# A change to a kernel

A Trainium2 kernel in Tile for eight cores. Each change is traced through the code before it is run; then its result is given, and at the end why.

## The inputs

From the reference program:

~~~python
kernel_name = 'mk_prb_d1_jaxref_r4_d49618'
~~~

The reference program's inputs, by name, type and shape, before any split over the cores:

~~~text
L0_attn_x: bfloat16 [8, 1024, 256]
L0_attn_W_in: bfloat16 [256, 512]
L0_attn_b_in: bfloat16 [512]
L0_attn_conv_w: bfloat16 [256, 1, 4]
L0_attn_conv_b: bfloat16 [256]
L0_attn_W_bc: bfloat16 [256, 32]
L0_attn_b_bc: bfloat16 [32]
L0_attn_W_dt: bfloat16 [256, 256]
L0_attn_b_dt: bfloat16 [256]
L0_attn_A_log: bfloat16 [256, 16]
L0_attn_D: bfloat16 [256]
L0_attn_W_out: bfloat16 [256, 256]
L0_attn_b_out: bfloat16 [256]
L0_attn_ln_g: bfloat16 [256]
L0_attn_ln_b: bfloat16 [256]
L0_ffn_gate_w: bfloat16 [256, 8]
L0_ffn_w1: bfloat16 [8, 256, 512]
L0_ffn_b1: bfloat16 [8, 512]
L0_ffn_ln1_g: bfloat16 [8, 512]
L0_ffn_ln1_b: bfloat16 [8, 512]
L0_ffn_w2: bfloat16 [8, 512, 256]
L0_ffn_b2: bfloat16 [8, 256]
L0_ffn_ln_g: bfloat16 [256]
L0_ffn_ln_b: bfloat16 [256]
~~~

## The kernel

This version passes the check below.

~~~python
from concourse import bass, mybir
from concourse.masks import make_identity
BF = mybir.dt.bfloat16
F32 = mybir.dt.float32
I32 = mybir.dt.int32
U32 = mybir.dt.uint32
ALU = mybir.AluOpType
ACT = mybir.ActivationFunctionType
AX = mybir.AxisListType
ENG = mybir.EngineType
EPS = 1e-5
NT = 8
NS = 23
BATCHES = [list(range(0, 6)), list(range(6, 12)), list(range(12, 18)), list(range(18, 23))]
LOOK = 12
def input_shard_spec():
    e8 = ("core_a", "core_b", "hbm")
    return {"L0_attn_x": (e8, None, None), "L0_ffn_w1": (e8, None, None), "L0_ffn_w2": (e8, None, None)}
def sync_dep(tc, a, b):
    tc.add_manual_dep(a.ins, b.ins.name, mybir.DependencyInfo(mybir.DependencyClass.Sync, mybir.DependencyReason.DATA), reason="dram rows")
def kernel(tc, ins, outs):
    nc = tc.nc
    V, S, G, T = nc.vector, nc.scalar, nc.gpsimd, nc.tensor
    dma = nc.sync.dma_start
    i_ = lambda n: ins["L0_" + n]
    with (
        tc.sbuf_pool(name="const", bufs=1) as cp,
        tc.sbuf_pool(name="work", bufs=1) as wp,
        tc.psum_pool(name="psum", bufs=1) as pp,
        tc.tile_pool(name="dram", bufs=1, space=bass.MemoryType.DRAM) as dp,
        tc.manual_schedule(engines={ENG.Activation, ENG.PE, ENG.DVE, ENG.Pool}),
    ):
        banks = [pp.tile([128, 512], F32, name=f"bank{i}") for i in range(4)]
        turn = [0]
        def view(b, off, shape, dt):
            n = 1
            for d in shape[1:]:
                n *= d
            cols = n if dt == F32 else n // 2
            a = banks[b][:, off:off + cols]
            if dt != F32:
                a = a.bitcast(dt)
            if len(shape) == 3:
                a = a.rearrange("p (a b) -> p a b", a=shape[1])
            elif len(shape) == 4:
                a = a.rearrange("p (a b c) -> p a b c", a=shape[1], b=shape[2])
            return a
        def pm(shape, dt, name):
            turn[0] += 1
            return view(turn[0] % 4, 0, shape, dt)
        halves = [0]
        def ph2(shape, dt):
            halves[0] += 1
            h = halves[0] % 8
            return view(h // 2, 256 * (h % 2), shape, dt)
        def spin(n):
            for _ in range(n):
                T.matmul(banks[0][:], fill[:, 0:128], fill[:], start=True, stop=True)
        ident = cp.tile([128, 128], BF, name="ident")
        make_identity(nc, ident[:])
        eps_c = cp.tile([128, 1], F32, name="eps_c")
        V.memset(eps_c[:], EPS)
        ones = cp.tile([128, 128], BF, name="ones")
        V.memset(ones[:], 1.0)
        fill = cp.tile([128, 512], BF, name="fill")
        V.memset(fill[:], 0.0)
        spin(13)
        x_sb = cp.tile([128, NT, 256], BF, name="x_sb", tag="x_sb")
        xv = i_("attn_x")[0].rearrange("(k p) d -> p k d", p=128)
        w_in = cp.tile([128, 2, 512], BF, name="w_in")
        dma(out=x_sb[:, 0:2, :], in_=xv[:, 0:2, :])
        dma(out=x_sb[:, 2:4, :], in_=xv[:, 2:4, :])
        cw = cp.tile([128, 2, 4], BF, name="cw")
        dma(out=cw[:], in_=i_("attn_conv_w")[:, 0, :].rearrange("(k p) j -> p k j", p=128))
        dma(out=w_in[:], in_=i_("attn_W_in")[:, :].rearrange("(k p) o -> p k o", p=128))
        a_log = cp.tile([128, 2, 16], BF, name="a_log")
        dma(out=a_log[:], in_=i_("attn_A_log")[:, :].rearrange("(k p) n -> p k n", p=128))
        cv = cp.tile([128, 10], BF, name="cv")
        for nm, a, b in (("attn_b_in", 0, 4), ("attn_conv_b", 4, 6), ("attn_b_dt", 6, 8), ("attn_D", 8, 10)):
            dma(out=cv[:, a:b], in_=i_(nm)[:].rearrange("(k p) -> p k", p=128))
        wraw = cp.tile([128, 4096], BF, name="wraw", tag="wraw")
        w1o = wraw[:, 0:1024].rearrange("p (k h) -> p k h", k=2)
        dma(out=w1o, in_=i_("ffn_w1")[0].rearrange("(k p) h -> p k h", p=128))
        dma(out=x_sb[:, 4:8, :], in_=xv[:, 4:8, :])
        w2o = wraw[:, 1024:2048].rearrange("p (k d) -> p k d", k=4)
        dma(out=w2o, in_=i_("ffn_w2")[0].rearrange("(k p) d -> p k d", p=128))
        w_bc = cp.tile([128, 2, 32], BF, name="w_bc")
        dma(out=w_bc[:], in_=i_("attn_W_bc")[:, :].rearrange("(k p) o -> p k o", p=128))
        w_dt = cp.tile([128, 2, 256], BF, name="w_dt")
        dma(out=w_dt[:], in_=i_("attn_W_dt")[:, :].rearrange("(k p) o -> p k o", p=128))
        gate_w = cp.tile([128, 2, 8], BF, name="gate_w")
        dma(out=gate_w[:], in_=i_("ffn_gate_w")[:, :].rearrange("(k p) o -> p k o", p=128))
        b_bcc = cp.tile([16, 1], BF, name="b_bcc")
        dma(out=b_bcc[:], in_=i_("attn_b_bc")[16:32].unsqueeze(1))
        b_bcr = cp.tile([128, 32], BF, name="b_bcr")
        V.memset(b_bcr[:], 0.0)
        dma(out=b_bcr[0:1, :], in_=i_("attn_b_bc")[:].unsqueeze(0))
        pid = nc.sync.partition_id()
        gown = cp.tile([128, 512], BF, name="gown")
        dma(out=gown[:], in_=i_("ffn_ln1_g")[bass.ds(pid, 1), :].rearrange("o h -> (o h)").partition_broadcast(128))
        b1row = cp.tile([128, 512], BF, name="b1row")
        dma(out=b1row[:], in_=i_("ffn_b1")[bass.ds(pid, 1), :].rearrange("o h -> (o h)").partition_broadcast(128))
        b1col = cp.tile([128, 4], BF, name="b1col")
        dma(out=b1col[:], in_=i_("ffn_b1")[bass.ds(pid, 1), :].rearrange("o (j p) -> p (o j)", p=128))
        zt = cp.tile([128, 256], BF, name="zt")
        V.memset(zt[:], 0.0)
        xs_d = dp.tile([NS * 128, 256], BF, name="xs_d")
        ys_d = dp.tile([NS * 128, 256], BF, name="ys_d")
        dma(out=xs_d[:, :].rearrange("(j p) d -> p j d", p=128), in_=zt[:].unsqueeze(1).to_broadcast([128, NS, 256]))
        b1_d = dp.tile([8, 2, 512], BF, name="b1_d")
        b1e = cp.tile([8, 512], BF, name="b1e")
        dma(out=b1e[:], in_=i_("ffn_b1")[:, :])
        g1e = cp.tile([8, 512], BF, name="g1e")
        dma(out=g1e[:], in_=i_("ffn_ln1_g")[:, :])
        l1e = cp.tile([8, 512], BF, name="l1e")
        dma(out=l1e[:], in_=i_("ffn_ln1_b")[:, :])
        dma(out=b1_d[:, 1, :], in_=l1e[:])
        brow = [cp.tile([128, 512], BF, name=f"brow{q}") for q in range(3)]
        for t in brow:
            G.memset(t[:], 0.0)
        b2e = cp.tile([128, 256], BF, name="b2e")
        V.memset(b2e[:], 0.0)
        b_outr = cp.tile([128, 256], BF, name="b_outr")
        V.memset(b_outr[:], 0.0)
        cwf = cp.tile([128, 2, 4], F32, name="cwf")
        G.tensor_copy(cwf[:], cw[:])
        dconv = cp.tile([128, 2, 4, 128], BF, name="dconv")
        for h in range(2):
            for j in range(4):
                G.tensor_scalar(dconv[:, h, j, :], ident[:], cwf[:, h, j:j + 1], None, op0=ALU.mult)
        cvf = cp.tile([128, 10], F32, name="cvf")
        G.tensor_copy(cvf[:], cv[:])
        b_in, conv_b, b_dt, dvec = cvf[:, 0:4], cvf[:, 4:6], cvf[:, 6:8], cvf[:, 8:10]
        b_bccf = cp.tile([16, 1], F32, name="b_bccf")
        G.tensor_copy(b_bccf[:], b_bcc[:])
        xs = cp.tile([128, 2, 1027], BF, name="xs", tag="xs")
        V.memset(xs[:, :, 0:3], 0.0)
        mhalf = cp.tile([128, 8], F32, name="mhalf")
        V.memset(mhalf[:], -0.5)
        e2s = [cp.tile([128, 128], BF, name=f"e2_{i}") for i in range(6)]
        for e2 in e2s:
            V.memset(e2[:], 0.0)
            V.memset(e2[:, 0:1], 1.0)
        mv = cp.tile([128, NT, 2], F32, name="mv")
        xn = cp.tile([128, NT, 256], BF, name="xn")
        xnT = cp.tile([128, 2, 1024], BF, name="xnT", tag="xnT")
        rstd0 = cp.tile([128, NT], F32, name="rstd0")
        sts = {}
        def ln_stats(k):
            sts[k] = wp.tile([128, 6], F32, name="st", bufs=4)
            V.bn_stats(sts[k][:], x_sb[:, k, :])
        def ln_aggr(k):
            V.bn_aggr(mv[:, k, :], sts[k][:])
        def ln_sqrt(c):
            S.activation(rstd0[:, c * 4:c * 4 + 4], mv[:, c * 4:c * 4 + 4, 1], ACT.Sqrt, bias=eps_c[:])
        def ln_pow(c):
            r = rstd0[:, c * 4:c * 4 + 4]
            G.tensor_scalar(r, mv[:, c * 4:c * 4 + 4, 1], EPS, None, op0=ALU.add)
            G.tensor_tensor(r, r, mhalf[:, 0:4], op=ALU.pow)
        def ln_apply(c):
            for k in range(c * 4, c * 4 + 4):
                V.tensor_scalar(xn[:, k, :], x_sb[:, k, :], mv[:, k, 0:1], rstd0[:, k:k + 1], op0=ALU.subtract, op1=ALU.mult)
        def x_trans(c, kp, act):
            pt = pm([128, 2, 2, 128], BF, "pt")
            for kk in range(2):
                k = c * 4 + kp * 2 + kk
                for h in range(2):
                    T.transpose(pt[:, h, kk, :], xn[:, k, h * 128:(h + 1) * 128], ident[:])
            k0 = c * 4 + kp * 2
            o, p = xnT[:, :, k0 * 128:(k0 + 2) * 128], pt[:].rearrange("p h k t -> p h (k t)")
            S.activation(o, p, ACT.Identity) if act else V.tensor_copy(o, p)
        CS = [slice(0, 512), slice(512, 1024)]
        gate = cp.tile([128, 2, 1024], BF, name="gate")
        xc = cp.tile([128, 2, 1024], BF, name="xc")
        dt = cp.tile([128, 2, 1024], BF, name="dt")
        u = cp.tile([128, 2, 1024], BF, name="u", tag="u")
        uT = cp.tile([128, NT, 256], BF, name="uT")
        btok = cp.tile([128, NT, 16], F32, name="btok")
        cT = cp.tile([16, 1024], BF, name="cT")
        c_d = dp.tile([16, 1024], BF, name="c_d")
        cbc = {}
        def in_proj(c, o):
            p = pm([128, 512], F32, "pin")
            for k in range(2):
                T.matmul(p[:], w_in[:, k, o * 128:(o + 1) * 128], xnT[:, k, CS[c]], start=k == 0, stop=k == 1)
            return p
        def ssm_in(c, h, act):
            p = in_proj(c, h)
            o = xs[:, h, 3 + c * 512:3 + (c + 1) * 512]
            if act:
                S.activation(o, p[:], ACT.Identity, bias=b_in[:, h:h + 1])
            else:
                V.tensor_scalar(o, p[:], b_in[:, h:h + 1], None, op0=ALU.add)
        def conv(c, h):
            p = pm([128, 512], F32, "pcv")
            for j in range(4):
                T.matmul(p[:], dconv[:, h, j, :], xs[:, h, c * 512 + j:c * 512 + j + 512], start=j == 0, stop=j == 3)
            S.activation(xc[:, h, CS[c]], p[:], ACT.Silu, bias=conv_b[:, h:h + 1])
        def gate_in(c, o):
            p = in_proj(c, 2 + o)
            S.activation(gate[:, o, CS[c]], p[:], ACT.Silu, bias=b_in[:, 2 + o:3 + o])
        def c_proj(c, act):
            sl = CS[c]
            p = pm([128, 512], F32, "pct")
            for k in range(2):
                T.matmul(p[:16, :], w_bc[:, k, 16:32], xc[:, k, sl], start=k == 0, stop=k == 1)
            if act:
                S.activation(cT[:, sl], p[:16, :], ACT.Identity, bias=b_bccf[:, 0:1])
            else:
                V.tensor_scalar(cT[:, sl], p[:16, :], b_bccf[:, 0:1], None, op0=ALU.add)
            dma(out=c_d[:, sl], in_=cT[:, sl])
        def c_bcast(c, q):
            t = wp.tile([128, 4, 512], BF, name="cbc", bufs=4)
            dma(out=t[:], in_=c_d[q * 4:q * 4 + 4, CS[c]].partition_broadcast(128))
            cbc[c, q] = t
        def b_proj(c):
            pb = pm([128, 4, 16], F32, "pb")
            for k in range(4):
                tk = slice(c * 512 + k * 128, c * 512 + (k + 1) * 128)
                for kk in range(2):
                    T.matmul(pb[:, k, :], xc[:, kk, tk], w_bc[:, kk, 0:16], start=kk == 0, stop=False)
                T.matmul(pb[:, k, :], ones[:], b_bcr[:, 0:16], start=False, stop=True)
            V.tensor_copy(btok[:, c * 4:c * 4 + 4, :], pb[:])
        def dt_proj(c, h):
            sl = CS[c]
            p = pm([128, 512], F32, "pdt")
            for k in range(2):
                T.matmul(p[:], w_dt[:, k, h * 128:(h + 1) * 128], xc[:, k, sl], start=k == 0, stop=k == 1)
            S.activation(dt[:, h, sl], p[:], ACT.Softplus, bias=b_dt[:, h:h + 1])
        def u_mul(c, h):
            V.tensor_tensor(u[:, h, CS[c]], dt[:, h, CS[c]], xc[:, h, CS[c]], op=ALU.mult)
        def u_trans(c, kp, act):
            pt = pm([128, 2, 2, 128], BF, "ptu")
            for h in range(2):
                for kk in range(2):
                    k = c * 4 + kp * 2 + kk
                    T.transpose(pt[:, kk, h, :], u[:, h, k * 128:(k + 1) * 128], ident[:])
            k0 = c * 4 + kp * 2
            o, p = uT[:, k0:k0 + 2, :], pt[:].rearrange("p k h t -> p k (h t)")
            S.activation(o, p, ACT.Identity) if act else V.tensor_copy(o, p)
        lst = cp.tile([128, 128], BF, name="lst")
        iota8 = cp.tile([128, 8], F32, name="iota8")
        iotas = cp.tile([1, NS], F32, name="iotas")
        dD = cp.tile([128, 2, 128], BF, name="dD")
        def consts():
            G.affine_select(out=lst[:], in_=ones[:], compare_op=ALU.is_gt, fill=0.0, base=0, pattern=[[1, 128]], channel_multiplier=-1)
            G.iota(iota8[:], [[1, 8]], base=0, channel_multiplier=0, allow_small_or_imprecise_dtypes=True)
            G.iota(iotas[:], [[1, NS]], base=0, channel_multiplier=0, allow_small_or_imprecise_dtypes=True)
        w_out = cp.tile([128, 2, 256], BF, name="w_out")
        def bcast(name, n):
            t = cp.tile([128, n], BF, name="bc_" + name)
            dma(out=t[:], in_=i_(name)[:].partition_broadcast(128))
            return t
        late = {}
        def late_loads():
            dma(out=b2e[:8, :], in_=i_("ffn_b2")[:, :])
            dma(out=w_out[:], in_=i_("attn_W_out")[:, :].rearrange("(k p) o -> p k o", p=128))
            dma(out=b_outr[0:1, :], in_=i_("attn_b_out")[:].unsqueeze(0))
            for n in ("attn_ln_g", "attn_ln_b", "ffn_ln_g", "ffn_ln_b"):
                late[n] = bcast(n, 256)
        def expert_biases():
            b1s = cp.tile([8, 2], F32, name="b1s")
            b2s = b1s
            V.tensor_reduce(b1s[:, 0:1], b1e[:], axis=AX.X, op=ALU.add)
            V.tensor_scalar(b1s[:, 0:1], b1s[:, 0:1], 1.0 / 512, None, op0=ALU.mult)
            V.tensor_scalar(b1e[:], b1e[:], b1s[:, 0:1], None, op0=ALU.subtract)
            V.tensor_reduce(b2s[:, 1:2], b2e[:8], axis=AX.X, op=ALU.add)
            V.tensor_scalar(b2s[:, 1:2], b2s[:, 1:2], 1.0 / 256, None, op0=ALU.mult)
            V.tensor_scalar(b2e[:8], b2e[:8], b2s[:, 1:2], None, op0=ALU.subtract)
            V.tensor_tensor(g1e[:], g1e[:], b1e[:], op=ALU.mult)
            dma(out=b1_d[:, 0, :], in_=g1e[:])
        def out_weights():
            wos = cp.tile([128, 2], F32, name="wos")
            V.tensor_reduce(wos[:], w_out[:], axis=AX.X, op=ALU.add)
            V.tensor_scalar(wos[:], wos[:], 1.0 / 256, None, op0=ALU.mult)
            for k in range(2):
                V.tensor_scalar(w_out[:, k, :], w_out[:, k, :], wos[:, k:k + 1], None, op0=ALU.subtract)
            bos = cp.tile([1, 1], F32, name="bos")
            V.tensor_reduce(bos[:], b_outr[0:1, :], axis=AX.X, op=ALU.add)
            V.tensor_scalar(bos[:], bos[:], 1.0 / 256, None, op0=ALU.mult)
            V.tensor_scalar(b_outr[0:1, :], b_outr[0:1, :], bos[:, 0:1], None, op0=ALU.subtract)
        xb = x_sb
        def residual():
            beb = cp.tile([128, 256], BF, name="beb")
            V.tensor_tensor(beb[:], late["attn_ln_b"][:], late["ffn_ln_b"][:], op=ALU.add)
            V.tensor_tensor(xb[:], x_sb[:], beb[:].unsqueeze(1).to_broadcast([128, NT, 256]), op=ALU.add)
        m8 = cp.tile([128, NT, 8], F32, name="m8")
        ix = cp.tile([128, NT, 8], U32, name="ix")
        ixf = cp.tile([128, NT, 2], F32, name="ixf")
        oh = cp.tile([128, NT * 2, 8], F32, name="oh")
        ohv = oh[:].rearrange("p (k s) e -> p k s e", s=2)
        mask = cp.tile([128, 9, 8], BF, name="mask")
        mf = mask[:].rearrange("p k e -> p (k e)")
        cum = cp.tile([128, 9, 8], F32, name="cum")
        pr = cp.tile([128, NT, 2, 8], F32, name="pr")
        pos = cp.tile([128, NT, 2], U32, name="pos")
        eti = cp.tile([1, NS], I32, name="eti")
        wts = cp.tile([128, NT, 2], F32, name="wts")
        combb = cp.tile([128, NT, 8], BF, name="combb")
        combT = cp.tile([128, NT, 128], BF, name="combT")
        def route_top():
            V.memset(mask[:, 8, :], 0.0)
            for k in range(NT):
                V.max(m8[:, k, :], lg[:, k, :])
            for k in range(NT):
                V.max_index(ix[:, k, :], m8[:, k, :], lg[:, k, :])
        def route_mask():
            V.tensor_copy(ixf[:], ix[:, :, 0:2])
            V.tensor_tensor(oh[:], iota8[:].unsqueeze(1).to_broadcast([128, NT * 2, 8]), ixf[:].rearrange("p k s -> p (k s)").unsqueeze(2).to_broadcast([128, NT * 2, 8]), op=ALU.is_equal)
            V.tensor_tensor(mask[:, 0:8, :], ohv[:, :, 0, :], ohv[:, :, 1, :], op=ALU.add)
        def route_count():
            pc = pm([128, 9, 8], F32, "pc")
            pcf = pc[:].rearrange("p k e -> p (k e)")
            T.matmul(pcf, lst[:], mf, start=True, stop=False, skip_group_check=True)
            for s in range(1, 9):
                T.matmul(pcf[:, s * 8:72], ones[:], mf[:, 0:72 - s * 8], start=False, stop=s == 8, skip_group_check=True)
            V.tensor_copy(cum[:], pc[:])
        def route_pos():
            ti = cp.tile([128, 8], I32, name="ti")
            V.tensor_scalar(ti[:], cum[:, 8, :], 127.0, None, op0=ALU.add)
            V.tensor_scalar(ti[:], ti[:], 7, None, op0=ALU.logical_shift_right)
            tf = cp.tile([128, 8], F32, name="tf")
            V.tensor_copy(tf[:], ti[:])
            one8 = cp.tile([128, 8], F32, name="one8")
            V.memset(one8[:], 1.0)
            tinc = cp.tile([128, 8], F32, name="tinc")
            V.tensor_tensor_scan(tinc[:], one8[:], tf[:], 0.0, op0=ALU.mult, op1=ALU.add)
            base = cp.tile([128, 8], F32, name="base")
            V.tensor_tensor(base[:], tinc[:], tf[:], op=ALU.subtract)
            V.tensor_scalar(base[:], base[:], 128.0, None, op0=ALU.mult)
            V.tensor_tensor(cum[:, 0:8, :], cum[:, 0:8, :], base[:].unsqueeze(1).to_broadcast([128, 8, 8]), op=ALU.add)
            V.tensor_tensor(pr[:], ohv, cum[:, 0:8, :].unsqueeze(2).to_broadcast([128, 8, 2, 8]), op=ALU.mult)
            posf = cp.tile([128, NT, 2], F32, name="posf")
            V.tensor_reduce(posf[:], pr[:], axis=AX.X, op=ALU.add)
            V.tensor_copy(pos[:], posf[:])
            late["tinc"] = tinc
        def route_tiles():
            cmp = cp.tile([1, NS, 8], F32, name="cmp")
            V.tensor_tensor(cmp[:], late["tinc"][0:1, :].unsqueeze(1).to_broadcast([1, NS, 8]), iotas[:].unsqueeze(2).to_broadcast([1, NS, 8]), op=ALU.is_le)
            etf = cp.tile([1, NS], F32, name="etf")
            V.tensor_reduce(etf[:], cmp[:], axis=AX.X, op=ALU.add)
            V.tensor_scalar(eti[:], etf[:], 7.0, None, op0=ALU.min)
        def route_w1():
            V.tensor_tensor(wts[:, :, 1], m8[:, :, 1], m8[:, :, 0], op=ALU.subtract)
            S.activation(wts[:, :, 1], wts[:, :, 1], ACT.Exp)
        def route_w2():
            V.tensor_scalar(wts[:, :, 0], wts[:, :, 1], 1.0, None, op0=ALU.add)
            V.reciprocal(wts[:, :, 0], wts[:, :, 0])
            V.tensor_tensor(wts[:, :, 1], wts[:, :, 1], wts[:, :, 0], op=ALU.mult)
            V.tensor_tensor(pr[:], ohv, wts[:].unsqueeze(3).to_broadcast([128, NT, 2, 8]), op=ALU.mult)
            V.tensor_tensor(combb[:], pr[:, :, 0, :], pr[:, :, 1, :], op=ALU.add)
            V.memset(combT[:], 0.0)
        def route_comb():
            ptc = pm([128, NT, 128], BF, "ptc")
            for k in range(NT):
                T.transpose(ptc[:8, k, :], combb[:, k, :], ident[:])
            S.activation(combT[:8], ptc[:8], ACT.Identity)
        scat = []
        def scatter(k):
            for s in range(2):
                ii = G.indirect_dma_start(out=xs_d[:, :], out_offset=bass.IndirectOffsetOnAxis(ap=pos[:, k, s:s + 1], axis=0), in_=xn[:, k, :], in_offset=None)
                if scat:
                    tc.declare_no_dep(ii.ins, group="scat", reason="rows are distinct")
                tc.add_to_no_dep_group("scat", ii.ins)
                scat.append(ii)
        xg = []
        def load_slots(b):
            tl = BATCHES[b]
            t = cp.tile([128, len(tl), 258], BF, name=f"xg{b}")
            G.memset(t[:, :, 256:257], 1.0)
            ld = dma(out=t[:, :, 0:256], in_=xs_d[tl[0] * 128:(tl[-1] + 1) * 128, :].rearrange("(j p) d -> p j d", p=128))
            for sc in scat:
                sync_dep(tc, ld, sc)
            xg.append(t)
        pay = cp.tile([128, 516 + 2048], BF, name="pay", tag="pay")
        mview = pay[:, 0:516].rearrange("p (k d) -> p k d", k=2)
        w1g = pay[:, 516:1540].rearrange("p (k h) -> p k h", k=2)
        w2c = pay[:, 1540:2564].rearrange("p (k d) -> p k d", k=4)
        w1c = wraw[:, 2048:3072].rearrange("p (k h) -> p k h", k=2)
        w1T = wraw[:, 3072:4096].rearrange("p (j d) -> p j d", j=4)
        rs = cp.tile([128, 8], F32, name="rs")
        b1cc = cp.tile([128, 4], BF, name="b1cc")
        sqj = wp.tile([128, 512], BF, name="sqj", bufs=1)
        def w1_sums():
            for k in range(2):
                S.activation(sqj[:], w1o[:, k, :], ACT.Identity, scale=1.0 / 512, accum_out=rs[:, k:k + 1])
        def w2_sums():
            for k in range(4):
                S.activation(sqj[:, 0:256], w2o[:, k, :], ACT.Identity, scale=1.0 / 256, accum_out=rs[:, 2 + k:3 + k])
        def b1_sums():
            S.activation(sqj[:], b1row[:], ACT.Identity, scale=-1.0 / 512, accum_out=rs[:, 6:7])
            S.activation(sqj[:], b1row[:], ACT.Square, bias=rs[:, 6:7], accum_out=rs[:, 7:8])
        def w1_centre():
            for k in range(2):
                V.tensor_scalar(w1c[:, k, :], w1o[:, k, :], rs[:, k:k + 1], None, op0=ALU.subtract)
        def w_fold():
            for k in range(2):
                V.tensor_tensor(w1g[:, k, :], w1c[:, k, :], gown[:], op=ALU.mult)
            for k in range(4):
                V.tensor_scalar(w2c[:, k, :], w2o[:, k, :], rs[:, 2 + k:3 + k], None, op0=ALU.subtract)
        def m_trans():
            V.tensor_scalar(b1cc[:], b1col[:], rs[:, 6:7], None, op0=ALU.add)
            V.memset(mview[:, :, 257:258], 0.0)
            V.tensor_scalar(mview[:, 0, 257:258], rs[:, 7:8], 1.0 / (512 * 128), None, op0=ALU.mult)
            pt = pm([128, 4, 256], BF, "pwt")
            for j in range(4):
                for k in range(2):
                    T.transpose(pt[:, j, k * 128:(k + 1) * 128], w1c[:, k, j * 128:(j + 1) * 128], ident[:])
            S.activation(w1T, pt[:], ACT.Identity)
        def m_mul():
            for k in range(2):
                p = pm([128, 256], F32, "pM")
                pv = pm([128, 2], F32, "pv")
                for j in range(4):
                    T.matmul(p[:], w1T[:, j, k * 128:(k + 1) * 128], w1T[:, j, :], start=j == 0, stop=j == 3)
                for j in range(4):
                    T.matmul(pv[:, 0:1], w1T[:, j, k * 128:(k + 1) * 128], b1cc[:, j:j + 1], start=j == 0, stop=j == 3)
                S.activation(mview[:, k, 0:256], p[:], ACT.Identity, scale=1.0 / 512)
                S.activation(mview[:, k, 256:257], pv[:, 0:1], ACT.Identity, scale=2.0 / 512)
        pg_ = {}
        def gating():
            pg = pm([128, NT, 8], F32, "pg")
            for k in range(NT):
                for kk in range(2):
                    T.matmul(pg[:, k, :], xnT[:, kk, k * 128:(k + 1) * 128], gate_w[:, kk, :], start=kk == 0, stop=kk == 1)
            pg_[0] = pg
        lg = cp.tile([128, NT, 8], F32, name="lg")
        aneg = cp.tile([128, 2, 16], F32, name="aneg")
        junk = cp.tile([128, 1], F32, name="junk")
        S.activation(aneg[:], a_log[:], ACT.Exp)
        for k in range(4):
            ln_stats(k)
        for k in range(4):
            ln_aggr(k)
        ln_sqrt(0)
        S.activation(junk[:], eps_c[:], ACT.Silu)
        V.reciprocal(rstd0[:, 0:4], rstd0[:, 0:4])
        ln_apply(0)
        x_trans(0, 0, False)
        x_trans(0, 1, True)
        spin(2)
        w1_sums()
        V.tensor_scalar(aneg[:], aneg[:], -1.0, None, op0=ALU.mult)
        ln_stats(4)
        ssm_in(0, 0, False)
        ssm_in(0, 1, True)
        spin(1)
        w2_sums()
        for k in range(5, 8):
            ln_stats(k)
        for k in range(4, 8):
            ln_aggr(k)
        ln_pow(1)
        conv(0, 0)
        conv(0, 1)
        w1_centre()
        ln_apply(1)
        w_fold()
        spin(1)
        dt_proj(0, 0)
        dt_proj(0, 1)
        c_proj(0, False)
        c_bcast(0, 0)
        b_proj(0)
        x_trans(1, 0, False)
        u_mul(0, 0)
        u_mul(0, 1)
        u_trans(0, 0, False)
        x_trans(1, 1, False)
        u_trans(0, 1, False)
        consts()
        WC = ((0, 516), (516, 2564))
        walls = [dp.tile([8, 128, b - a], BF, name=f"wall{q}") for q, (a, b) in enumerate(WC)]
        gather = tc.collective(replica_groups=[list(range(8))], shared_outs=[w[:] for w in walls], sems=2)
        def w_gather(q, cc):
            cc.remote_dma_broadcast_einops(walls[q][:], pay[:, WC[q][0]:WC[q][1]], remote_sem=cc.sems[q], repeat="R p f -> S R p f")
            cc.wait_inc(cc.sems[q], 16, acquire=[walls[q][:]])
        state = {}
        def st_l1(i):
            e = nc.sync.value_load(eti[0:1, i:i + 1], min_val=0, max_val=7)
            t = wp.tile([128, 516], BF, name="wm", bufs=4)
            dma(out=t[:], in_=walls[0][bass.ds(e, 1), :, :].rearrange("o p f -> p (o f)"))
            state["e", i], state["wm", i] = e, t
        def st_l2(i):
            e = state["e", i]
            t = wp.tile([128, 2048], BF, name="wgt", bufs=4)
            dma(out=t[:], in_=walls[1][bass.ds(e, 1), :, :].rearrange("o p f -> p (o f)"))
            dma(out=brow[i % 3][0:2, :], in_=b1_d[bass.ds(e, 1), :, :].rearrange("o r h -> r (o h)"))
            state["wg", i] = t
        def st_a1(i):
            b, j = i // 6, i % 6
            if j == 0:
                state["ss", b] = wp.tile([128, 6], F32, name="ss", bufs=2)
            x = xg[b][:, j, :]
            pt = view(1, 384, [128, 2, 128], BF)
            for k in range(2):
                T.transpose(pt[:, k, :], x[:, k * 128:(k + 1) * 128], ident[:])
            xt = wp.tile([128, 2, 128], BF, name="xt", bufs=3)
            S.activation(xt[:], pt[:], ACT.Identity)
            state["xt", i] = xt
        def st_a2(i):
            b, j = i // 6, i % 6
            wm, xt = state["wm", i], state["xt", i]
            ph = view(0, 0, [128, 257], F32)
            for k in range(2):
                T.matmul(ph[:], xt[:, k, :], wm[:, k * 258:k * 258 + 257], start=k == 0, stop=False)
            T.matmul(ph[:, 256:257], ones[:], wm[:, 257:258], start=False, stop=True)
            state["ph", i] = ph
        def st_a3(i):
            b, j = i // 6, i % 6
            ph = state["ph", i]
            sq = wp.tile([128, 257], BF, name="sq", bufs=1)
            V.scalar_tensor_tensor(sq[:], ph[:], 1.0, xg[b][:, j, 0:257], op0=ALU.mult, op1=ALU.mult, accum_out=state["ss", b][:, j:j + 1])
        def st_r(b, q):
            lo, hi = 3 * q, min(3 * q + 3, len(BATCHES[b]))
            if q == 0:
                state["t", b] = wp.tile([128, 6], F32, name="mt", bufs=2)
                state["r", b] = wp.tile([128, 6], F32, name="mr", bufs=2)
            t, r = state["t", b], state["r", b]
            G.tensor_scalar(t[:, lo:hi], state["ss", b][:, lo:hi], EPS, None, op0=ALU.add)
            G.tensor_tensor(r[:, lo:hi], t[:, lo:hi], mhalf[:, lo:hi], op=ALU.pow)
            for j in range(lo, hi):
                G.tensor_tensor(e2s[j][:, 1:2], t[:, j:j + 1], r[:, j:j + 1], op=ALU.mult)
        def st_b(i):
            b, j = i // 6, i % 6
            dg = wp.tile([128, 128], BF, name="dg", bufs=2)
            V.tensor_scalar(dg[:], ident[:], state["r", b][:, j:j + 1], None, op0=ALU.mult)
            x = xg[b][:, j, :]
            px = view(1, 0, [128, 3, 128], F32)
            for k in range(2):
                T.matmul(px[:, k, :], x[:, k * 128:(k + 1) * 128], dg[:], start=True, stop=True)
            T.matmul(px[:, 2, :], e2s[j][:], dg[:], start=True, stop=True)
            xst = wp.tile([128, 3, 128], BF, name="xst", bufs=6)
            S.activation(xst[:], px[:], ACT.Identity)
            state["xst", i] = xst
        def st_c1(i):
            wg, xst = state["wg", i], state["xst", i]
            pt = view(2, 0, [128, 4, 128], F32)
            for j in range(4):
                hj = slice(j * 128, (j + 1) * 128)
                for k in range(2):
                    T.matmul(pt[:, j, :], wg[:, k * 512 + j * 128:k * 512 + (j + 1) * 128], xst[:, k, :], start=k == 0, stop=False)
                T.matmul(pt[:, j, :], brow[i % 3][:, hj], xst[:, 2, :], start=False, stop=True)
            gl = wp.tile([128, 4, 128], BF, name="gl", bufs=2)
            S.activation(gl[:], pt[:], ACT.Gelu)
            state["gl", i] = gl
        def st_c2(i):
            wg, gl = state["wg", i], state["gl", i]
            py_ = view(3, 0, [128, 256], F32)
            for j in range(4):
                T.matmul(py_[:], gl[:, j, :], wg[:, 1024 + j * 256:1024 + (j + 1) * 256], start=j == 0, stop=j == 3)
            state["py", i] = py_
        def st_c3(i):
            ye = wp.tile([128, 256], BF, name="ye", bufs=3)
            S.activation(ye[:], state["py", i][:], ACT.Identity)
            dma(out=ys_d[i * 128:(i + 1) * 128, :], in_=ye[:])
        ob = cp.tile([128, NT, 256], BF, name="ob", tag="pay")
        def norm1(p):
            sq = wp.tile([128, 256], BF, name="sqn", bufs=2)
            ss = wp.tile([128, 1], F32, name="ssn", bufs=4)
            S.activation(sq[:], p[:], ACT.Square, scale=1.0 / 16, accum_out=ss[:])
            t = wp.tile([128, 1], F32, name="tn", bufs=4)
            r = wp.tile([128, 1], F32, name="rn", bufs=4)
            G.tensor_scalar(t[:], ss[:], EPS, None, op0=ALU.add)
            G.tensor_tensor(r[:], t[:], mhalf[:, 0:1], op=ALU.pow)
            return r
        def norm2(p, r, gb, k, out):
            o = wp.tile([128, 256], BF, name="o", bufs=2)
            V.scalar_tensor_tensor(o[:], p[:], r[:], gb[:], op0=ALU.mult, op1=ALU.mult)
            V.tensor_tensor(out[:, k, :], xb[:, k, :], o[:], op=ALU.add)
        def moe_get(k):
            yg_ = []
            for s in range(2):
                t = wp.tile([128, 256], BF, name="yge", bufs=6)
                G.indirect_dma_start(out=t[:], out_offset=None, in_=ys_d[:, :], in_offset=bass.IndirectOffsetOnAxis(ap=pos[:, k, s:s + 1], axis=0))
                yg_.append(t)
            state["yg", k] = yg_
        def moe_mm(k):
            p = ph2([128, 256], F32)
            T.matmul(p[:], combT[:, k, :], b2e[:], start=True, stop=False)
            T.matmul(p[:], ident[:], xn[:, k, :], start=False, stop=False)
            for s in range(2):
                dg = wp.tile([128, 128], BF, name="dgw", bufs=3)
                V.tensor_scalar(dg[:], ident[:], wts[:, k, s:s + 1], None, op0=ALU.mult)
                T.matmul(p[:], dg[:], state["yg", k][s][:], start=False, stop=s == 1)
            state["mo", k] = (p, norm1(p))
        def moe_fin(k, out):
            p, r = state["mo", k]
            norm2(p, r, late["ffn_ln_g"], k, out)
        def mam_mm(k):
            tk = slice(k * 128, (k + 1) * 128)
            p = ph2([128, 256], F32)
            for h in range(2):
                T.matmul(p[:], yg[:, h, tk], w_out[:, h, :], start=h == 0, stop=False)
            T.matmul(p[:], ones[:], b_outr[:], start=False, stop=False)
            T.matmul(p[:], ident[:], xn[:, k, :], start=False, stop=True)
            state["ma", k] = (p, norm1(p))
        def mam_fin(k, out):
            p, r = state["ma", k]
            norm2(p, r, late["attn_ln_g"], k, out)
        steps = [(c, h, n) for c in range(2) for n in range(16) for h in range(2)]
        hend = cp.tile([128, 2, 16], F32, name="hend")
        yg = cp.tile([128, 2, 1024], BF, name="yg", tag="xnT")
        bd, dAs, pys, pbs, hss, hcs = {}, {}, {}, {}, {}, {}
        plan = {}
        def at(j, f, *a):
            plan.setdefault(j, []).append((f, a))
        def do_exp(j):
            c, h, n = steps[j]
            dA = wp.tile([128, 512], BF, name="dA", bufs=LOOK + 2)
            S.activation(dA[:], dt[:, h, CS[c]], ACT.Exp, scale=aneg[:, h, n:n + 1])
            dAs[j] = dA
        def do_bd(c, n):
            t = wp.tile([128, 4, 128], BF, name="bdiag", bufs=5)
            G.affine_select(out=t[:], in_=btok[:, c * 4:c * 4 + 4, n:n + 1].to_broadcast([128, 4, 128]), compare_op=ALU.is_equal, fill=0.0, base=0, pattern=[[0, 4], [-1, 128]], channel_multiplier=1)
            bd[c, n] = t
        def do_b(j):
            c, h, n = steps[j]
            p = pp.tile([128, 512], F32, name="bps", bufs=2)
            for k in range(4):
                T.matmul(p[:, k * 128:(k + 1) * 128], uT[:, c * 4 + k, h * 128:(h + 1) * 128], bd[c, n][:, k, :], start=True, stop=True)
            pbs[j] = p
        def do_scan(j):
            c, h, n = steps[j]
            hs = wp.tile([128, 512], BF, name="hs", bufs=6)
            V.tensor_tensor_scan(hs[:], dAs[j][:], pbs[j][:], 0.0 if c == 0 else hend[:, h, n:n + 1], op0=ALU.mult, op1=ALU.add)
            hss[j] = hs
        def do_c(j):
            c, h, n = steps[j]
            hc = wp.tile([128, 512], BF, name="hc", bufs=4)
            eng = V if j in DVEC else G
            eng.tensor_tensor(hc[:], hss[j][:], cbc[c, n // 4][:, n % 4, :], op=ALU.mult)
            hcs[j] = hc
            if c == 0:
                G.tensor_copy(hend[:, h, n:n + 1], hss[j][:, 511:512])
        def do_y(j):
            c, h, n = steps[j]
            if n == 0:
                pys[c, h] = pp.tile([128, 512], F32, name="y", bufs=2)
                T.matmul(pys[c, h][:], dD[:, h, :], xc[:, h, CS[c]], start=True, stop=False)
            py = pys[c, h]
            T.matmul(py[:], ident[:], hcs[j][:], start=False, stop=n == 15)
            if n == 15:
                V.tensor_tensor(yg[:, h, CS[c]], py[:], gate[:, h, CS[c]], op=ALU.mult)
        DVEC = set(range(0, 11)) | set(range(49, 64))
        at(0, gating)
        at(0, lambda: V.tensor_copy(lg[:], pg_[0][:]))
        at(0, route_top)
        at(0, route_mask)
        at(0, route_count)
        at(0, route_pos)
        at(2, b1_sums)
        at(3, m_trans)
        at(5, m_mul)
        at(3, late_loads)
        for k in range(8):
            at(2 + (k * 3) // 4, scatter, k)
        at(9, lambda: [load_slots(b) for b in range(4)])
        at(4, route_tiles)
        at(2, c_bcast, 0, 1)
        at(4, c_bcast, 0, 2)
        at(5, c_bcast, 0, 3)
        at(4, ssm_in, 1, 0, True)
        at(5, ssm_in, 1, 1, True)
        at(6, conv, 1, 0)
        at(6, conv, 1, 1)
        at(7, gate_in, 0, 0)
        at(7, gate_in, 0, 1)
        at(8, gate_in, 1, 0)
        at(8, gate_in, 1, 1)
        at(8, dt_proj, 1, 0)
        at(8, dt_proj, 1, 1)
        at(9, c_proj, 1, True)
        at(9, b_proj, 1)
        at(9, u_mul, 1, 0)
        at(9, u_mul, 1, 1)
        at(10, u_trans, 1, 0, True)
        at(10, u_trans, 1, 1, True)
        at(10, expert_biases)
        at(33, out_weights)
        at(34, residual)
        at(35, route_w1)
        at(36, route_w2)
        at(48, route_comb)
        for q in range(4):
            at(18 + 3 * q, c_bcast, 1, q)
        WIN = {5, 6, 7, 8}
        for b, tl in enumerate(BATCHES):
            s0 = 12 + 9 * b
            for q, i in enumerate(tl):
                at(s0 + q - 2, st_l1, i)
                at(s0 + q + 5, st_l2, i)
                at(s0 + q, st_a1, i)
                at(s0 + 1 + q, st_a2, i)
                at(s0 + 2 + q, st_a3, i)
                at(s0 + 6 + q // 3 * 2 + q % 3 // 2, st_b, i)
                at(s0 + 7 + q, st_c1, i)
                at(s0 + 8 + q, st_c2, i)
                at(s0 + 8 + q, st_c3, i)
            at(s0 + 5, st_r, b, 0)
            at(s0 + 1 + len(tl), st_r, b, 1)
            WIN |= set(range(s0 + 7, s0 + 7 + len(tl)))
        early = [st_a3]
        order = [st_a3, st_c2, st_c3, st_a2, st_r, st_b, st_a1, 0, 0, 0, st_c1]
        for k in range(4):
            at(50 + k // 2, mam_mm, k)
            at(51 + k // 2, mam_fin, k, xb)
        for k in range(NT):
            a = 52 + k
            at(a, moe_get, k)
            at(a + 3, moe_mm, k)
            at(a + 4, moe_fin, k, ob if k < 4 else xb)
        for n in range(2):
            do_bd(0, n)
        def d_diag():
            for h in range(2):
                G.tensor_scalar(dD[:, h, :], ident[:], dvec[:, h:h + 1], None, op0=ALU.mult)
        at(0, d_diag)
        opened = {}
        def open_gather():
            opened["g"] = gather.__enter__()
        def close_gather():
            gather.__exit__(None, None, None)
        at(1, open_gather)
        at(2, lambda: w_gather(1, opened["g"]))
        at(6, lambda: w_gather(0, opened["g"]))
        at(6, close_gather)
        every = []
        def open_send():
            every.extend(cp.tile([128, 8, 512], BF, name=f"every{q}", tag="wraw" if q == 0 else f"every{q}") for q in range(4))
            opened["s"] = tc.collective(replica_groups=[list(range(8))], shared_outs=[t[:] for t in every], sems=4)
            opened["f"] = opened["s"].__enter__()
        def send(q):
            opened["f"].remote_dma_broadcast_einops(every[q][:], ob[:, 2 * q:2 * q + 2, :].rearrange("p k d -> p (k d)"), remote_sem=opened["f"].sems[q], repeat="R p f -> S p R f")
            opened["f"].wait_inc(opened["f"].sems[q], 16, acquire=[every[q][:]])
            for k in range(2):
                t0 = (2 * q + k) * 128
                dma(out=outs[0][:, t0:t0 + 128, :].rearrange("r p d -> p r d"), in_=every[q][:, :, k * 256:(k + 1) * 256])
        at(56, open_send)
        at(60, send, 0)
        at(62, send, 1)
        ne = 0
        while ne < 3:
            do_exp(ne)
            ne += 1
        do_b(0)
        for j in range(64 + 6):
            lim = 0
            while j < 64 and ne < 64 and (ne <= j + 1 or (ne < j + LOOK and lim < (4 if j > 10 else 2) and j not in WIN)):
                do_exp(ne)
                ne += 1
                lim += 1
            todo = sorted(plan.get(j, ()), key=lambda fa: order.index(fa[0]) if fa[0] in order else 9)
            for f, a in todo:
                if f in early:
                    f(*a)
            if j + 1 < 64:
                do_b(j + 1)
            if j < 64:
                do_scan(j)
            if 2 <= j < 66:
                do_c(j - 2)
            nb = j // 2 + 2
            if j % 2 == 0 and nb < 32:
                do_bd(nb // 16, nb % 16)
            if 4 <= j < 68:
                do_y(j - 4)
            for f, a in todo:
                if f not in early:
                    f(*a)
        for j in range(64 + 6, 80):
            for f, a in plan.get(j, ()):
                f(*a)
        for k in range(4, 8):
            mam_mm(k)
            if k > 4:
                mam_fin(k - 1, ob)
                if k == 6:
                    send(2)
        mam_fin(7, ob)
        send(3)
        opened["s"].__exit__(None, None, None)
~~~

## The check

Each version is built for the chip and then run in the instruction-level simulator with its race detector on. The run must end, and the outputs must be finite and agree with the reference within bounds. A version can fail by a data race, a semaphore race, a deadlock, NaN or inf, wrong values, a read of memory that it has not written, or a refusal by the build. The simulator fills memory that was never written with NaN and refuses most reads of bytes that still belong to an earlier tile. Tile gives a tile its slot at its first write; tiles of one tag take their slots in the order in which the code first writes them, while other ready work may be reordered; a deadlock over slots is found when the kernel is built.

## Change 1, to the kernel above

~~~diff
--- before.py
+++ after.py
@@ -28,7 +28,7 @@
         tc.sbuf_pool(name="work", bufs=1) as wp,
         tc.psum_pool(name="psum", bufs=1) as pp,
         tc.tile_pool(name="dram", bufs=1, space=bass.MemoryType.DRAM) as dp,
-        tc.manual_schedule(engines={ENG.Activation, ENG.PE, ENG.DVE, ENG.Pool}),
+        tc.manual_schedule(engines={ENG.Activation, ENG.PE, ENG.DVE, ENG.Pool, ENG.SP}),
     ):
         banks = [pp.tile([128, 512], F32, name=f"bank{i}") for i in range(4)]
         turn = [0]
@@ -478,7 +478,7 @@
         state = {}
         def st_l1(i):
             e = nc.sync.value_load(eti[0:1, i:i + 1], min_val=0, max_val=7)
-            t = wp.tile([128, 516], BF, name="wm", bufs=4)
+            t = wp.tile([128, 516], BF, name="wm", bufs=6)
             dma(out=t[:], in_=walls[0][bass.ds(e, 1), :, :].rearrange("o p f -> p (o f)"))
             state["e", i], state["wm", i] = e, t
         def st_l2(i):
@@ -553,7 +553,7 @@
         def st_c3(i):
             ye = wp.tile([128, 256], BF, name="ye", bufs=3)
             S.activation(ye[:], state["py", i][:], ACT.Identity)
-            dma(out=ys_d[i * 128:(i + 1) * 128, :], in_=ye[:])
+            nc.scalar.dma_start(out=ys_d[i * 128:(i + 1) * 128, :], in_=ye[:])
         ob = cp.tile([128, NT, 256], BF, name="ob", tag="pay")
         def norm1(p):
             sq = wp.tile([128, 256], BF, name="sqn", bufs=2)
@@ -688,7 +688,7 @@
         for b, tl in enumerate(BATCHES):
             s0 = 12 + 9 * b
             for q, i in enumerate(tl):
-                at(s0 + q - 2, st_l1, i)
+                at(s0 + q - (2 if b == 0 else 4), st_l1, i)
                 at(s0 + q + 5, st_l2, i)
                 at(s0 + q, st_a1, i)
                 at(s0 + 1 + q, st_a2, i)
@@ -701,7 +701,7 @@
             at(s0 + 1 + len(tl), st_r, b, 1)
             WIN |= set(range(s0 + 7, s0 + 7 + len(tl)))
         early = [st_a3]
-        order = [st_a3, st_c2, st_c3, st_a2, st_r, st_b, st_a1, 0, 0, 0, st_c1]
+        order = [st_a3, st_l1, st_a2, st_r, st_b, st_a1, st_c2, st_c3, st_l2, 0, st_c1]
         for k in range(4):
             at(50 + k // 2, mam_mm, k)
             at(51 + k // 2, mam_fin, k, xb)
@@ -721,10 +721,10 @@
             opened["g"] = gather.__enter__()
         def close_gather():
             gather.__exit__(None, None, None)
-        at(1, open_gather)
-        at(2, lambda: w_gather(1, opened["g"]))
+        at(5, open_gather)
+        at(10, lambda: w_gather(1, opened["g"]))
         at(6, lambda: w_gather(0, opened["g"]))
-        at(6, close_gather)
+        at(10, close_gather)
         every = []
         def open_send():
             every.extend(cp.tile([128, 8, 512], BF, name=f"every{q}", tag="wraw" if q == 0 else f"every{q}") for q in range(4))
~~~

### Trace

1. The diff, hunk by hunk.
 - `tc.manual_schedule(engines={...})` gains `ENG.SP`, so the sync queue joins Activation, PE, DVE and Pool in the order written.
 - Tag `wm`: `bufs` 4 to 6, [128, 516] BF.
 - `st_c3`: the `ys_d` store moves from `dma` (sync) to `nc.scalar.dma_start`.
 - `st_l1` for batches 1 to 3 moves two steps earlier (`s0 + q - 4`).
 - `order`: `st_l1` gets key 1, `st_c2` and `st_c3` keys 6 and 7, `st_l2` key 8, with `st_c1` last at 10 and unlisted functions at 9.
 - `open_gather` moves from step 1 to 5, `w_gather(1)` from 2 to 10, `close_gather` from 6 to 10.

2. `wm` ring. Batch 1 has s0 = 21, so `st_l1(6)` runs at step 17 and `st_l1(11)` at 22. With six slots, tile 6 takes the slot of tile 0, whose reader `st_a2(0)` is at step 13. Tile 11 takes that of tile 5, read at step 18. Batch 3, s0 = 39: tile 18 at step 35 takes the slot of tile 12, read at 31. Growth is 2 x 1056 = 2112 bytes per partition, each slot being 1032 bytes padded to a multiple of 32. Every reader precedes the new write, so this ring closes.

3. `st_c3` on the scalar queue. `ye` is written by ACT, then stored by a DMA issued from ACT. It is a plain bf16 copy from SBUF to DRAM, which the Trainium skill's DMA page allows from ACT. The later `moe_get` reads `ys_d` as a tile, so Tile tracks the dependency. `ye` has three slots, and for its data a store waits only on the ACT write just before it. Nothing cyclic arises there.

4. Gather. `m_mul` (step 5) is added to `plan[5]` before `open_gather`, and all have key 9, so the stable sort keeps them in that order. `w_gather(0)` at step 6 sends `mview` after `m_mul`. `st_l1(0)` falls in step 10 with key 1, before `close_gather` in the same step; is the read of `walls[0]` too early? The `wait_inc(... acquire=[walls[0][:]])` was written at step 6, and `send` likewise reads `every[q]` inside its own open context after an acquire. `walls[1]` is acquired at step 10 and first read by `st_l2(0)` at step 17. The ordering holds as printed.

5. `wgt` and `brow`. `st_l2(i)` is at s0+q+5, `st_c1` at s0+7+q, `st_c2` at s0+8+q. `st_l2(i+4)` comes at s0+q+9, after `st_c2(i)`. `st_l2(i+3)` overwrites `brow[i % 3]` at s0+q+8, after `st_c1(i)`. These are safe in written order.

6. With SP in written order, any sync DMA that must wait for a slot holds up all the sync DMAs after it: the Trainium skill's DMA page says the semaphore wait is done on the issuing sequencer before dispatch. Does any sync DMA take a slot whose last reader is written later? The tag `cbc` has `bufs=4`, and tiles are first written in the order (0,0), (0,1), (0,2), (0,3), (1,0), ... at steps setup, 2, 4, 5, then 18, 21, 24, 27.
 - (1,0) at 18: tile (0,0) is read by `do_c(0..7)`, last at step 9. Free.
 - (1,1) at 21: tile (0,1) is read by `do_c(8..15)`, last at step 17. Free.
 - (1,2) at 24: tile (0,2) is read by `do_c(16..23)`, last at step 25, one step later.
 - (1,3) at 27: tile (0,3) is read by `do_c(24..31)`, last at step 33, six steps later.

7. The wait at step 24. `do_c(23)` on Pool needs `do_scan(23)` (step 23) and an `hc` slot. `hc` has four slots, so it needs `do_y(19)`, on PE at step 23. Both precede step 24 and depend on sync DMAs before the blocked one. This is only a stall.

8. The wait at step 27. By then three slots hold (1,0), (1,1) and (1,2), so (1,3) can only take that of (0,3). The sync queue stops at that DMA until `do_c(31)` has read. `st_l2(7)`, also in step 27, has key 8 against 9 for `c_bcast`, so it is already issued; `st_l2(8)` is at 21+2+5 = 28 and stands behind the blocked DMA.

9. What does `do_c(31)` need? j = 31 is not in `DVEC`, so it runs on Pool at step 33. Its `hc` is the fourth after that of `do_c(27)`, so it needs the slot of `do_c(27)` or another of the ring freed; `do_c(28)`, `(29)`, `(30)` use the other three. The reader of `hcs[27]` is `do_y(27)`, a PE matmul at step 31.

10. What stands before `do_y(27)` on PE? In step 30 the order is `do_b(31)`, `do_y(26)`, then the late plan, which includes `st_c1(8)`: 21+7+2 = 30. It reads `wgt` tile 8 through `wg[:, k * 512 + ...]` and `brow[2]`, both loaded by `st_l2(8)`. PE is under the manual schedule, so `do_b(32)` and `do_y(27)` of step 31 come after it.

11. The chain closes: the `cbc` (1,3) DMA on SP waits for `do_c(31)`; `do_c(31)` waits for `do_y(27)` through the `hc` slot; `do_y(27)` stands behind `st_c1(8)` on PE; `st_c1(8)` needs `st_l2(8)`; `st_l2(8)` stands behind the `cbc` DMA on SP. Could another resource open it? A fifth `cbc` or `hc` slot does not exist (`bufs=4` for both), and `st_l2` uses `dma = nc.sync.dma_start`. Before the change SP was not listed, so the `st_l2` loads could go ahead of the waiting `cbc` load.

12. Weighing. Steps 2 to 5 show no wrong bytes. The cycle of step 11 does not depend on timing: it follows from the written order on SP, PE and Pool and two four-slot rings, so it is expected on every schedule, most likely already when the build assigns slots. The forecast is a deadlock.

Verdict before the run: it deadlocks (chance of passing: 6 in 100).

### Result

The version deadlocked.

~~~text
concourse.bass_interp.DeadlockException: Deadlock detected!
Tile cbc_1577 (needed by I-1578, InstDMACopy from kernel.py::214) is waiting for a slot of tag 'cbc' (without tag= or offset=, a tile's tag is its name) of pool 'work' (bufs=4); all of that tag's slots are held by cbc_1127, cbc_1288, cbc_1429, cbc_666.
Tile hc_1859 (needed by I-1860, InstTensorTensor from kernel.py::632) is waiting for a slot of tag 'hc' (without tag= or offset=, a tile's tag is its name) of pool 'work' (bufs=4); all of that tag's slots are held by hc_1641, hc_1701, hc_1761, hc_1816.
If the tiles on a line above must be live at the same time, raise bufs= for their tag or give some of them another tag.
Core 0, ins I-1595, InstTensorLoad from kernel.py::480 deadlocked waiting for instruction I-1578, InstDMACopy from kernel.py::214 to start in instruction I-1595
Core 0, ins I-1597, InstRegisterAlu from kernel.py::480 deadlocked waiting for instruction I-1595, InstTensorLoad from kernel.py::480 to start in instruction I-1597
Core 0, ins I-1599, InstRegisterAlu from kernel.py::480 deadlocked waiting for instruction I-1595, InstTensorLoad from kernel.py::480 to start in instruction I-1599
Core 0, ins I-1604, InstDMACopy from kernel.py::482 deadlocked waiting for instruction I-1602, InstSeqAssert from kernel.py::480 to start in instruction I-1604
Core 0, ins I-1604, InstDMACopy from kernel.py::482 deadlocked waiting for
~~~

## Trying a fix

Steps 8 to 11 of the trace found this fault: `cbc_1577` is likely the (1,3) load, `cbc_666` to `cbc_1429` fill the four slots, and `hc_1859` is the Pool side. The repair tried here places each second-half `c_bcast` after its slot's last `do_c`, without further space.

~~~diff
--- before.py
+++ after.py
@@ -684,5 +684,5 @@
         at(48, route_comb)
         for q in range(4):
-            at(18 + 3 * q, c_bcast, 1, q)
+            at(18 + 5 * q, c_bcast, 1, q)
         WIN = {5, 6, 7, 8}
         for b, tl in enumerate(BATCHES):
~~~

The four loads move to steps 18, 23, 28 and 33. Their slots have last readers at 9, 17, 25 and 33, and in step 33 `do_c(31)` is written before the late plan. First uses come at 34, 42, 50 and 58. No space is added. The remaining risks are seven live `st_l1` register values instead of six, and the `walls[0]` read inside the open collective; neither looks fatal. Chance of passing: 85 in 100.

The patched version passed the check.

The run confirms that the spread load steps pass the check with the rest of the change kept; the patched version was not run on a chip. The patch cures the fault. It gives up lead for three loads: (1,1) moves from 21 to 23, (1,2) from 24 to 28 and (1,3) from 27 to 33, though the cycle involved (1,3) alone. A fifth `cbc` slot, at 4096 bytes per partition, is an untested alternative.

## Why change 1 failed

The rule comes from the code and the message: on in-order queues, a load that waits for a slot must not have written behind it anything on which the slot's last reader depends. The passing kernel has the same `18 + 3 * q`, but SP was outside the manual schedule, so ready loads could be placed ahead of the waiting one.

On a chip. The build stops while the instructions are being ordered, so no program exists and nothing reaches a chip.

The trace in hindsight. The forecast of a deadlock was right. Steps 8 to 11 decided it, and they hold.

The message bears out step 12's "most likely already when the build assigns slots" through its slot-wait lines. It also supports step 7: three later `cbc` tiles, likely (1,0) to (1,2), hold slots, so the wait at step 24 did resolve. The patched version passed with the moved gather and the new `order` kept, so neither hid a second fault that the check finds.

To carry over. When a DMA queue is added to a manual schedule, check each slotted load on it: the last reader of the slot it takes must not depend, through other in-order engines and rings, on anything written after it on that queue.
